# A change to a kernel

A Trainium2 kernel in Tile for eight cores. Each change is traced through the code before it is run; then its result is given, and at the end why.

## The inputs

From the reference program:

~~~python
kernel_name = 'mk_adj_preln_d4_adj_r2_d4028e'
~~~

The reference program's inputs, by name, type and shape, before any split over the cores:

~~~text
x: bfloat16 [3327, 256]
adj: bfloat16 [3327, 3327]
L0_gnn_W: bfloat16 [256, 256]
L0_gnn_a: bfloat16 [512, 1]
L0_gnn_wtrans: bfloat16 [512, 256]
L1_gnn_W: bfloat16 [256, 256]
L1_gnn_b: bfloat16 [256]
L2_gnn_weight: bfloat16 [256, 256]
L3_gnn_t: bfloat16 [1]
L3_gnn_weight: bfloat16 [256, 256]
~~~

## The kernel

This version passes the check below. Lines that stand in the diff are not repeated here, as marked.

~~~python
from contextlib import ExitStack
from concourse import bass, mybir
from concourse.masks import make_identity
ALU = mybir.AluOpType
ACT = mybir.ActivationFunctionType
AX = mybir.AxisListType
BF = mybir.dt.bfloat16
F32 = mybir.dt.float32
I32 = mybir.dt.int32
N = 3327
D = 256
OWN = 416
NT = 4
SZ = [112, 112, 96, 96]
OFF = [0, 112, 224, 320]
KN = [7, 7, 6, 6]
K0 = [0, 7, 14, 20]
NK = 26
TAIL = 8
SH = 2
PW = 416 + SH
EPS = 1e-5
GROUPS = [list(range(8))]
def input_shard_spec():
    return {}
def kernel(tc, ins, outs):
    nc = tc.nc
    x, adj, out = ins["x"], ins["adj"], outs[0]
    with (
        tc.sbuf_pool(name="sb", bufs=1) as sb,
        tc.sbuf_pool(name="wk", bufs=2) as wk,
        tc.psum_pool(name="ps", bufs=1) as ps,
    ):
        def acc_tile(t, shape, dt, nm):
            return ps.tile(shape, dt, name=nm, tag=f"acc{t}")
        def z_tile(shape, dt, nm):
            return ps.tile(shape, dt, name=nm, tag="z", bufs=2)
        def m_tile(shape, dt, nm):
            return ps.tile(shape, dt, name=nm, tag="m", bufs=2)
        def load_rows(eng, pid, dst, src, f, t):
            body = bass.AP(src, 0, [[NK * f, 128], [f, NK - 1], [1, f]])
            kn = KN[t] - (t == 3)
            rows = body[bass.ds(pid * 16, 16), K0[t]:K0[t] + kn, :].rearrange("p a f -> a p f")
            eng.dma_start(out=dst[0:16 * kn, t, 0:f], in_=rows)
            if t == 3:
                tail = bass.AP(src, (NK - 1) * f, [[NK * f, 127], [1, f]])
# ... lines 47 to 132 stand in the diff
                self.es = ExitStack()
                self.cc = self.es.enter_context(tc.collective(replica_groups=GROUPS, shared_outs=[dst[:]], sems=NT))
                self.inc = [0] * NT
            def view(self, t):
                return self.dst[:, K0[t]:K0[t] + KN[t], 0:self.w]
            def send(self, t, src):
                self.inc[t] = self.cc.remote_dma_broadcast_einops(
                    self.view(t), src[:SZ[t], 0:self.w], remote_sem=self.cc.sems[t],
                    repeat="R (a p) f -> S (R p) a f", sizes={"p": 16})
            def finish(self):
# ... lines 143 to 195 stand in the diff
        v2 = sb.tile([128, NK], F32, name="v2")
# ... lines 197 to 211 stand in the diff
            X = Xf.rearrange("p (P k) -> p P k", k=NK)
            Pn = sb.tile([128, 3328], BF, name="Pn")
            rm = sb.tile([128, 1], F32, name="rm")
            for t in range(NT):
                s = SZ[t]
# ... lines 217 to 223 stand in the diff
                    nc.vector.tensor_scalar(out=E[:s], in0=Xf[:s], scalar1=wh1[:s, t:t + 1], scalar2=None, op0=ALU.add)
                    nc.vector.scalar_tensor_tensor(out=Xf[:s], in0=E[:s], scalar=0.2, in1=E[:s], op0=ALU.mult, op1=ALU.max)
                    nc.vector.tensor_scalar(out=Xf[:s], in0=Xf[:s], scalar1=sgn, scalar2=None, op0=ALU.mult)
                    nc.vector.tensor_scalar(out=E[:s], in0=At, scalar1=0.0, scalar2=1.0, op0=ALU.is_gt, op1=ALU.subtract)
                    nc.vector.scalar_tensor_tensor(out=Xf[:s], in0=E[:s], scalar=1e30, in1=Xf[:s], op0=ALU.mult, op1=ALU.add)
                    nc.vector.tensor_reduce(out=rm[:s], in_=Xf[:s], axis=AX.X, op=ALU.max)
                    nc.vector.tensor_scalar(out=Xf[:s], in0=Xf[:s], scalar1=rm[:s], scalar2=None, op0=ALU.subtract)
                    nc.scalar.activation(out=Pn[:s], in_=Xf[:s], func=ACT.Exp)
# ... lines 232 to 238 stand in the diff
            nc.vector.memset(l8[:], 0.0)
            nc.vector.memset(l2[:], 0.0)
            nc.vector.memset(w1bc[:], 0.0)
            nc.vector.memset(nw2[:], 0.0)
            nc.vector.memset(rho[:], 0.0)
            nc.vector.memset(v2[:], 1.0)
            nc.vector.memset(u2[:], 1.0)
            nc.vector.memset(U2B[:, :, 1], 1.0)
        Wt = sb.tile([128, 4, D], BF, name="Wt")
        nc.sync.dma_start(out=Wt[:], in_=ins["L0_gnn_wtrans"][:, :].rearrange("(b p) f -> p b f", p=128))
        W1 = sb.tile([128, 2, D], BF, name="W1")
        nc.sync.dma_start(out=W1[:], in_=ins["L1_gnn_W"][:, :].rearrange("(b p) f -> p b f", p=128))
        W2r = sb.tile([128, 2, D], BF, name="W2r")
        nc.sync.dma_start(out=W2r[:], in_=ins["L2_gnn_weight"][:, :].rearrange("(b p) f -> p b f", p=128))
        W3 = sb.tile([128, 2, D], BF, name="W3")
        nc.sync.dma_start(out=W3[:], in_=ins["L3_gnn_weight"][:, :].rearrange("(b p) f -> p b f", p=128))
        b1 = sb.tile([128, D], BF, name="b1")
# ... lines 256 to 289 stand in the diff
            s = SZ[t]
            for sg, P, h in ((0, MP, rxA), (1, MM, hM)):
# ... lines 292 to 316 stand in the diff
                else:
                    nc.vector.tensor_scalar(out=gp[:, d, :], in0=rho[:], scalar1=v1[:, k:k + 1], scalar2=v2[:, k:k + 1], op0=ALU.mult, op1=ALU.max)
            nc.vector.tensor_tensor(out=MM[:, kk, SH:], in0=sw[:], in1=PM[:, bass.ds(flag, 1), kk, SH:].rearrange("p o k i -> p (o k) i"), op=ALU.min)
            nc.vector.tensor_tensor(out=MP[:, kk, SH:], in0=gp[:], in1=MP[:, kk, SH:], op=ALU.mult)
            if k0 < NK - TAIL:
# ... lines 322 to 346 stand in the diff
            nc.vector.bn_stats(out=st[:s], in_=xr[:s, t, :])
            m2 = wk.tile([128, 2], F32, name="m2", bufs=4)
            nc.vector.bn_aggr(out=m2[:s], in_=st[:s])
            return m2
        def norm_relu(t, m2, bias, dst):
            s = SZ[t]
            lv = wk.tile([128, 3], F32, name="lv")
            nc.scalar.activation(out=lv[:s, 0:1], in_=m2[:s, 1:2], func=ACT.Ln, bias=epst[:s])
            kw = {} if bias is None else {"bias": bias}
            nc.scalar.activation(out=lv[:s, 1:2], in_=lv[:s, 0:1], func=ACT.Exp, scale=-0.5, **kw)
            nc.vector.tensor_scalar(out=lv[:s, 2:3], in0=m2[:s, 0:1], scalar1=lv[:s, 1:2], scalar2=-1.0, op0=ALU.mult, op1=ALU.mult)
# ... lines 358 to 384 stand in the diff
            nc.vector.scalar_tensor_tensor(out=zz[:s], in0=z[:s, 1, :], scalar=rec[:s, t, 1:2], in1=u[:s], op0=ALU.mult, op1=ALU.add)
            ez = wk.tile([128, D], F32, name="ez")
# ... lines 387 to 401 stand in the diff
            seen = set()
            def passes(tj, ti):
                s = SZ[ti]
                for k in range(K0[tj], K0[tj] + KN[tj]):
                    for b in range(2):
                        nc.tensor.matmul(ac[ti][:, b, :s], lhsT=rx[:, k, b * 128:(b + 1) * 128], rhs=T[:, k, OFF[ti]:OFF[ti] + s], start=(ti not in seen), stop=(k == K0[3] + KN[3] - 1), skip_group_check=True)
                        seen.add(ti)
            for ti in range(NT):
                passes(0, ti)
            passes(1, 0), passes(1, 1), passes(2, 0), passes(3, 0)
            if extra:
                for t in range(NT):
                    extra(t)
            passes(2, 1)
            finish(0, ac)
            passes(3, 1)
            passes(1, 2)
            finish(1, ac)
            passes(2, 2), passes(3, 2)
            passes(1, 3)
            finish(2, ac)
            passes(2, 3), passes(3, 3)
            finish(3, ac)
        def project(t, ac, W, extra=None):
            s = SZ[t]
            yt = wk.tile([128, 4, 112], BF, name="yt")
            if extra is None:
                nc.scalar.copy(yt[:, 0, :s], ac[t][:, 0, :s])
                nc.vector.tensor_copy(yt[:, 1, :s], ac[t][:, 1, :s])
            else:
                nc.vector.scalar_tensor_tensor(out=yt[:, 0:2, :s], in0=ac[t][:, :, :s], scalar=ts[:], in1=extra, op0=ALU.mult, op1=ALU.add)
            z = z_tile([128, D], F32, "z")
            for b in range(2):
                nc.tensor.matmul(z[:s, :], lhsT=yt[:, b, :s], rhs=W[:, b, :], start=(b == 0), stop=(b == 1))
            return z
        ex1 = Exchange(rxA, D)
        def finish1(t, ac):
            s = SZ[t]
            z = project(t, ac, W1)
            zz = wk.tile([128, D], F32, name="zz")
            nc.vector.scalar_tensor_tensor(out=zz[:s], in0=z[:s], scalar=dis[:s, t:t + 1], in1=b1[:s], op0=ALU.mult, op1=ALU.add)
            nc.vector.scalar_tensor_tensor(out=xr[:s, t, :], in0=zz[:s], scalar=0.0, in1=xr[:s, t, :], op0=ALU.max, op1=ALU.add)
            m2 = stats(t)
            m = outgoing("mine2")
            nc.vector.tensor_scalar(out=m[:s, :], in0=xr[:s, t, :], scalar1=m2[:s, 0:1], scalar2=None, op0=ALU.is_gt)
            ex1.send(t, m)
        layer("a1", rxB, finish1)
        ex1.finish()
        W2 = sb.tile([128, 2, D], BF, name="W2")
        pw2 = m_tile([128, 2, D], BF, "pw2")
        for ob in range(2):
            for db in range(2):
                nc.tensor.matmul(pw2[:, db, ob * 128:(ob + 1) * 128], lhsT=sg2[:, ob, db * 128:(db + 1) * 128], rhs=idb[:], is_transpose=True, start=True, stop=True)
        nc.scalar.copy(W2[:], pw2[:])
        ex2 = Exchange(rxB, D)
        mine3 = []
        def finish2(t, ac):
            s = SZ[t]
            z = project(t, ac, W2)
            nc.vector.scalar_tensor_tensor(out=xr[:s, t, :], in0=z[:s], scalar=0.0, in1=xr[:s, t, :], op0=ALU.max, op1=ALU.add)
            m2 = stats(t)
            m = outgoing("mine3")
            norm_relu(t, m2, None, m[:s, :])
            ex2.send(t, m)
            mine3.append(m)
        layer("a2", rxA, finish2)
        ex2.finish()
        hT = [None] * NT
        def own_part(t):
            s = SZ[t]
            ph = m_tile([128, 2, 112], BF, "ph")
            for b in range(2):
                nc.tensor.matmul(ph[:, b, :s], lhsT=mine3[t][:s, b * 128:(b + 1) * 128], rhs=idb[:s, :s], is_transpose=True, start=True, stop=True)
            hT[t] = sb.tile([128, 2, 112], BF, name=f"hT{t}")
            nc.scalar.activation(out=hT[t][:, :, :s], in_=ph[:, :, :s], func=ACT.Copy, scale=omt[:])
        ex3 = Exchange(rxA, D)
        def finish3(t, ac):
            s = SZ[t]
            z = project(t, ac, W3, hT[t][:, :, :s])
            m = outgoing("mine4")
            nc.vector.tensor_tensor(out=m[:s, :], in0=z[:s], in1=xr[:s, t, :], op=ALU.add)
            ex3.send(t, m)
        layer("a3", rxB, finish3, own_part)
        ex3.finish()
        body = bass.AP(out, 0, [[NK * D, 128], [D, NK - 1], [1, D]])
        for t in range(NT):
            kn = KN[t] - (t == 3)
            nc.sync.dma_start(out=body[:, K0[t]:K0[t] + kn, :], in_=rxA[:, K0[t]:K0[t] + kn, 0:D])
        tail = bass.AP(out, (NK - 1) * D, [[NK * D, 127], [1, D]])
        nc.sync.dma_start(out=tail, in_=rxA[:127, NK - 1, 0:D])
~~~

## The check

Each version is built for the chip and then run in the instruction-level simulator with its race detector on. The run must end, and the outputs must be finite and agree with the reference within bounds. A version can fail by a data race, a semaphore race, a deadlock, NaN or inf, wrong values, a read of memory that it has not written, or a refusal by the build. The simulator fills memory that was never written with NaN and refuses most reads of bytes that still belong to an earlier tile. Tile gives a tile its slot at its first write; tiles of one tag take their slots in the order in which the code first writes them, while other ready work may be reordered; a deadlock over slots is found when the kernel is built.

## Change 1, to the kernel above

~~~diff
--- before.py
+++ after.py
@@ -47,86 +47,56 @@
                 last = (pid * OWN + (OWN - 1)) % N
                 eng.dma_start(out=dst[80:95, t, 0:f], in_=tail[bass.ds(pid * 16, 15), :])
                 eng.dma_start(out=dst[95:96, t, 0:f], in_=src[bass.ds(last, 1), :])
+        front = ExitStack()
+        front.enter_context(tc.manual_schedule())
         W0 = sb.tile([128, 2, D], BF, name="W0")
         abc = sb.tile([128, 2, D], BF, name="abc")
         xin = sb.tile([128, NT, D], BF, name="xin")
         A = sb.tile([128, NT, 3328], BF, name="A")
+        warm = sb.tile([128, 512], BF, name="warm")
+        idf = sb.tile([128, 128], F32, name="idf")
+        idb = sb.tile([128, 128], BF, name="idb")
+        epst = sb.tile([128, 1], F32, name="epst")
+        m1t = sb.tile([128, 1], F32, name="m1t")
+        onesA = sb.tile([128, 32], BF, name="onesA")
+        U2B = sb.tile([128, NK, 32], BF, name="U2B")
+        sel = sb.tile([128, 2], F32, name="sel")
+        mv = sb.tile([128, NT, 2], F32, name="mv")
+        T = sb.tile([128, NK, OWN], BF, name="T")
+        PM = sb.tile([128, 2, NK, PW], BF, name="PM")
+        MP, MM = PM[:, 0], PM[:, 1]
+        rxA = sb.tile([128, NK, D + 2], BF, name="rxA")
+        rxB = sb.tile([128, NK, D], BF, name="rxB")
+        hM = sb.tile([128, NK, D], BF, name="hM")
+        nc.vector.memset(warm[:], 0.0)
         nc.gpsimd.memset(A[:, :, N:N + 1], 0.0)
         pid_a = nc.scalar.partition_id()
         pid_s = nc.sync.partition_id()
+        load_rows(nc.sync, pid_s, A, adj, N, 0)
+        nc.sync.dma_start(out=W0[:], in_=ins["L0_gnn_W"][:, :].rearrange("(b p) f -> p b f", p=128))
+        nc.sync.dma_start(out=abc[:], in_=ins["L0_gnn_a"][:, :].rearrange("(w f) o -> (o w) f", w=2).partition_broadcast(128))
         for t in range(NT):
             load_rows(nc.scalar, pid_a, xin, x, D, t)
+        for t in range(1, NT):
             load_rows(nc.sync, pid_s, A, adj, N, t)
-        nc.gpsimd.dma_start(out=W0[:], in_=ins["L0_gnn_W"][:, :].rearrange("(b p) f -> p b f", p=128))
-        nc.gpsimd.dma_start(out=abc[:], in_=ins["L0_gnn_a"][:, :].rearrange("(w f) o -> (o w) f", w=2).partition_broadcast(128))
         nc.scalar.preload_act_table_set("natural_log_exp_and_others")
-        warm = sb.tile([128, 512], BF, name="warm")
-        nc.gpsimd.memset(warm[:], 0.0)
         def keep_warm(n):
             w = z_tile([128, 512], F32, "warmup")
             for _ in range(n):
                 nc.tensor.matmul(w[:], lhsT=warm[:, 0:128], rhs=warm[:], start=True, stop=True)
-        keep_warm(10)
-        idf = sb.tile([128, 128], F32, name="idf")
+        keep_warm(9)
         make_identity(nc, idf[:])
-        idb = sb.tile([128, 128], BF, name="idb")
-        nc.vector.tensor_copy(idb[:], idf[:])
-        epst = sb.tile([128, 1], F32, name="epst")
         nc.vector.memset(epst[:], EPS)
-        m1t = sb.tile([128, 1], F32, name="m1t")
         nc.vector.memset(m1t[:], -1.0)
-        onesA = sb.tile([128, 32], BF, name="onesA")
         nc.vector.memset(onesA[:], 0.0)
         nc.vector.memset(onesA[:, 0:1], 1.0)
-        U2B = sb.tile([128, NK, 32], BF, name="U2B")
+        nc.vector.memset(mv[:], 1.0)
+        nc.vector.tensor_copy(idb[:], idf[:])
+        nc.vector.tensor_reduce(out=sel[:], in_=idf[:].rearrange("p (c m) -> p m c", m=32)[:, 0:2, :], axis=AX.X, op=ALU.add)
         nc.gpsimd.memset(U2B[:], 0.0)
-        sel = sb.tile([128, 2], F32, name="sel")
-        nc.vector.tensor_reduce(out=sel[:], in_=idf[:].rearrange("p (c m) -> p m c", m=32)[:, 0:2, :], axis=AX.X, op=ALU.add)
-        mv = sb.tile([128, NT, 2], F32, name="mv")
-        nc.vector.memset(mv[:], 1.0)
-        for t in range(NT):
-            s = SZ[t]
-            st = wk.tile([128, 6], F32, name="st")
-            nc.vector.bn_stats(out=st[:s], in_=xin[:s, t, :])
-            nc.vector.bn_aggr(out=mv[:s, t, :], in_=st[:s])
-        lnv = sb.tile([128, NT], F32, name="lnv")
-        rstd = sb.tile([128, NT], F32, name="rstd")
-        nmr = sb.tile([128, NT], F32, name="nmr")
-        for h in (slice(0, 2), slice(2, 4)):
-            nc.scalar.activation(out=lnv[:, h], in_=mv[:, h, 1], func=ACT.Ln, bias=epst[:])
-            nc.scalar.activation(out=rstd[:, h], in_=lnv[:, h], func=ACT.Exp, scale=-0.5)
-            nc.vector.scalar_tensor_tensor(out=nmr[:, h], in0=mv[:, h, 0], scalar=-1.0, in1=rstd[:, h], op0=ALU.mult, op1=ALU.mult)
-        wac = sb.tile([128, 2, 2], F32, name="wac")
-        for b in range(2):
-            for w in range(2):
-                junk = wk.tile([128, D], F32, name="junk")
-                nc.vector.tensor_tensor_reduce(out=junk[:], in0=W0[:, b, :], in1=abc[:, w, :], scale=1.0, scalar=0.0, op0=ALU.mult, op1=ALU.add, accum_out=wac[:, b, w:w + 1])
-        wab = sb.tile([128, 2, D], F32, name="wab")
-        for w in range(2):
-            pw = m_tile([128, D], F32, "pw")
-            for b in range(2):
-                nc.tensor.matmul(pw[:, b * 128:(b + 1) * 128], lhsT=wac[:, b, w:w + 1].to_broadcast([128, 128]), rhs=idf[:], start=True, stop=True)
-            nc.scalar.copy(wab[:, w, :], pw[:])
-        nrm = sb.tile([128, 2], F32, name="nrm")
-        for w in range(2):
-            junk = wk.tile([128, D], F32, name="junka")
-            nc.scalar.activation(out=junk[:], in_=wab[:, w, :], func=ACT.Square, accum_out=nrm[:, w:w + 1])
-        lg = sb.tile([128, 2], F32, name="lg")
-        nc.vector.tensor_scalar(out=lg[:], in0=nrm[:], scalar1=1e-12, scalar2=1e12, op0=ALU.max, op1=ALU.min)
-        nc.scalar.activation(out=lg[:], in_=lg[:], func=ACT.Ln)
-        nc.scalar.activation(out=lg[:], in_=lg[:], func=ACT.Exp, scale=0.5)
-        fl = sb.tile([1, 1], I32, name="fl")
-        flf = sb.tile([1, 1], F32, name="flf")
-        nc.vector.scalar_tensor_tensor(out=flf[:], in0=lg[0:1, 0:1], scalar=0.8, in1=lg[0:1, 1:2], op0=ALU.mult, op1=ALU.add)
-        nc.vector.tensor_scalar(out=flf[:], in0=flf[:], scalar1=70.0 / 16.0, scalar2=None, op0=ALU.is_le)
-        nc.vector.tensor_scalar(out=fl[:], in0=flf[:], scalar1=0.5, scalar2=None, op0=ALU.is_lt)
-        with tc.high_priority():
-            flag = nc.values_load(fl[0:1, 0:1], min_val=0, max_val=1)
-        wh1 = sb.tile([128, NT], F32, name="wh1")
-        own2 = sb.tile([128, NT], F32, name="own2")
-        rxA = sb.tile([128, NK, D + 2], BF, name="rxA")
-        rxB = sb.tile([128, NK, D], BF, name="rxB")
-        hM = sb.tile([128, NK, D], BF, name="hM")
+        nc.gpsimd.memset(MP[:, :, 0:1], 1.0)
+        nc.gpsimd.memset(MP[:, :, 1:2], 0.0)
+        nc.gpsimd.affine_select(out=MP[:, NK - 1, 0:1], in_=MP[:, NK - 1, 0:1], compare_op=ALU.is_ge, fill=0.0, base=126, pattern=[[0, 1]], channel_multiplier=-1)
         class Exchange:
             def __init__(self, dst, w):
                 self.dst, self.w = dst, w
@@ -143,53 +113,146 @@
                 for t in range(NT):
                     self.cc.wait_inc(self.cc.sems[t], self.inc[t], acquire=[self.view(t)])
                 self.es.close()
-        ex = Exchange(rxA, D + 2)
-        for t in range(NT):
-            s = SZ[t]
-            m = wk.tile([128, D + 2], BF, name="mine0", bufs=4)
-            nc.scalar.activation(out=m[:s, 0:D], in_=xin[:s, t, :], func=ACT.Relu, scale=rstd[:s, t:t + 1], bias=nmr[:s, t:t + 1])
+        def cols(t):
+            return slice(SH + OFF[t], SH + OFF[t] + SZ[t])
+        def transposes(t, tj):
+            s = SZ[t]
+            At = A[:s, t, :].rearrange("i (P k) -> i k P", k=NK)
+            pt = acc_tile((NT * t + tj) % 4, [128, KN[tj], s], BF, f"tr{t}_{tj}")
+            for a in range(KN[tj]):
+                nc.tensor.matmul(pt[:, a, :], lhsT=At[:, K0[tj] + a, :], rhs=idb[:s, :s], is_transpose=True, start=True, stop=True)
+            return pt
+        def evac(t, tj, pt, act):
+            dst = T[:, K0[tj]:K0[tj] + KN[tj], OFF[t]:OFF[t] + SZ[t]]
+            if act:
+                nc.scalar.copy(dst, pt[:])
+            else:
+                nc.vector.tensor_copy(dst, pt[:])
+        def mask(t, tj, eng):
+            ks = slice(K0[tj], K0[tj] + KN[tj])
+            eng.tensor_scalar(out=MP[:, ks, cols(t)], in0=T[:, ks, OFF[t]:OFF[t] + SZ[t]], scalar1=0.0, scalar2=None, op0=ALU.is_gt)
+        def strip_sum(pd, k, first, final, ones, src):
+            c = k % 4
+            nc.tensor.matmul(pd[32 * c:32 * c + 32, :], lhsT=ones, rhs=src, start=first, stop=final, tile_position=(0, 32 * c), skip_group_check=True)
+        def stat(t):
+            st = wk.tile([128, 6], F32, name="st")
+            nc.vector.bn_stats(out=st[:SZ[t]], in_=xin[:SZ[t], t, :])
+            nc.vector.bn_aggr(out=mv[:SZ[t], t, :], in_=st[:SZ[t]])
+        lnv = sb.tile([128, NT], F32, name="lnv")
+        rstd = sb.tile([128, NT], F32, name="rstd")
+        nmr = sb.tile([128, NT], F32, name="nmr")
+        mine0 = [wk.tile([128, D + 2], BF, name="mine0", bufs=4) for _ in range(NT)]
+        wh1 = sb.tile([128, NT], F32, name="wh1")
+        own2 = sb.tile([128, NT], F32, name="own2")
+        wab = sb.tile([128, 2, D], F32, name="wab")
+        def normalise(t):
+            h = slice(t, t + 2)
+            nc.scalar.activation(out=lnv[:, h], in_=mv[:, h, 1], func=ACT.Ln, bias=epst[:])
+            nc.scalar.activation(out=rstd[:, h], in_=lnv[:, h], func=ACT.Exp, scale=-0.5)
+            nc.vector.scalar_tensor_tensor(out=nmr[:, h], in0=mv[:, h, 0], scalar=-1.0, in1=rstd[:, h], op0=ALU.mult, op1=ALU.mult)
+        def h0(t):
+            s = SZ[t]
+            nc.scalar.activation(out=mine0[t][:s, 0:D], in_=xin[:s, t, :], func=ACT.Relu, scale=rstd[:s, t:t + 1], bias=nmr[:s, t:t + 1])
+        def dot(t, w, out):
+            s = SZ[t]
             junk = wk.tile([128, D], F32, name="junk")
-            nc.vector.tensor_tensor_reduce(out=junk[:s], in0=m[:s, 0:D], in1=wab[:s, 1, :], scale=1.0, scalar=0.0, op0=ALU.mult, op1=ALU.add, accum_out=own2[:s, t:t + 1])
+            nc.vector.tensor_tensor_reduce(out=junk[:s], in0=mine0[t][:s, 0:D], in1=wab[:s, w, :], scale=1.0, scalar=0.0, op0=ALU.mult, op1=ALU.add, accum_out=out[:s, t:t + 1])
+        def second(t):
+            s, m = SZ[t], mine0[t]
+            dot(t, 1, own2)
             nc.vector.tensor_copy(m[:s, D:D + 1], own2[:s, t:t + 1])
             nc.vector.tensor_tensor(out=m[:s, D + 1:D + 2], in0=own2[:s, t:t + 1], in1=m[:s, D:D + 1], op=ALU.subtract)
-            ex.send(t, m)
-            junk = wk.tile([128, D], F32, name="junk")
-            nc.vector.tensor_tensor_reduce(out=junk[:s], in0=m[:s, 0:D], in1=wab[:s, 0, :], scale=1.0, scalar=0.0, op0=ALU.mult, op1=ALU.add, accum_out=wh1[:s, t:t + 1])
+        ex = Exchange(rxA, D + 2)
+        stat(0)
+        wac = sb.tile([128, 2, 2], F32, name="wac")
+        for b in range(2):
+            for w in range(2):
+                junk = wk.tile([128, D], F32, name="junk")
+                nc.vector.tensor_tensor_reduce(out=junk[:], in0=W0[:, b, :], in1=abc[:, w, :], scale=1.0, scalar=0.0, op0=ALU.mult, op1=ALU.add, accum_out=wac[:, b, w:w + 1])
+        stat(1)
+        normalise(0)
+        h0(0)
+        p0 = [transposes(0, tj) for tj in range(2)]
+        pws = []
+        for w in (1, 0):
+            pw = m_tile([128, D], F32, "pw")
+            for b in range(2):
+                nc.tensor.matmul(pw[:, b * 128:(b + 1) * 128], lhsT=wac[:, b, w:w + 1].to_broadcast([128, 128]), rhs=idf[:], start=True, stop=True)
+            pws.append(pw)
+            if w == 1:
+                nc.scalar.copy(wab[:, w, :], pw[:])
+        p0 += [transposes(0, tj) for tj in range(2, 4)]
+        h0(1)
+        nc.scalar.copy(wab[:, 0, :], pws[1][:])
+        for tj in range(3):
+            evac(0, tj, p0[tj], True)
+        mask(0, 0, nc.gpsimd)
+        second(0)
+        second(1)
+        evac(0, 3, p0[3], False)
+        mask(0, 1, nc.vector), mask(0, 2, nc.vector), mask(0, 3, nc.vector)
+        ex.send(0, mine0[0])
+        ex.send(1, mine0[1])
+        stat(2)
+        stat(3)
+        normalise(2)
+        p1 = [transposes(1, tj) for tj in range(4)]
+        keep_warm(1)
+        h0(2)
+        h0(3)
+        for tj in range(3):
+            evac(1, tj, p1[tj], True)
+        nrm = sb.tile([128, 2], F32, name="nrm")
+        lg = sb.tile([128, 2], F32, name="lg")
+        fl = sb.tile([1, 1], I32, name="fl")
+        flf = sb.tile([1, 1], F32, name="flf")
+        for w in range(2):
+            junk = wk.tile([128, D], F32, name="junka")
+            nc.scalar.activation(out=junk[:], in_=wab[:, w, :], func=ACT.Square, accum_out=nrm[:, w:w + 1])
+        dot(0, 0, wh1)
+        dot(1, 0, wh1)
+        second(2)
+        second(3)
+        nc.vector.tensor_scalar(out=lg[:], in0=nrm[:], scalar1=1e-12, scalar2=1e12, op0=ALU.max, op1=ALU.min)
+        nc.scalar.activation(out=lg[:], in_=lg[:], func=ACT.Ln)
+        nc.scalar.activation(out=lg[:], in_=lg[:], func=ACT.Exp, scale=0.5)
+        ex.send(2, mine0[2])
+        ex.send(3, mine0[3])
         ex.finish()
+        evac(1, 3, p1[3], False)
+        mask(1, 0, nc.vector), mask(1, 1, nc.vector), mask(1, 2, nc.vector), mask(1, 3, nc.vector)
+        nc.vector.scalar_tensor_tensor(out=flf[:], in0=lg[0:1, 0:1], scalar=0.8, in1=lg[0:1, 1:2], op0=ALU.mult, op1=ALU.add)
+        nc.vector.tensor_scalar(out=flf[:], in0=flf[:], scalar1=70.0 / 16.0, scalar2=None, op0=ALU.is_le)
+        nc.vector.tensor_scalar(out=fl[:], in0=flf[:], scalar1=0.5, scalar2=None, op0=ALU.is_lt)
+        p2 = [transposes(2, tj) for tj in range(4)]
+        keep_warm(1)
+        for tj in range(3):
+            evac(2, tj, p2[tj], True)
+        flag = nc.values_load(fl[0:1, 0:1], min_val=0, max_val=1)
+        dot(2, 0, wh1)
+        dot(3, 0, wh1)
         w1bc = sb.tile([128, OWN], F32, name="w1bc")
+        rho = sb.tile([128, OWN], BF, name="rho")
         pb = m_tile([128, OWN], F32, "pb")
         for t in range(NT):
             s = SZ[t]
             nc.tensor.matmul(pb[:, OFF[t]:OFF[t] + s], lhsT=wh1[:s, t:t + 1].to_broadcast([s, 128]), rhs=idf[:s, :s], start=True, stop=True)
+        p3 = [transposes(3, tj) for tj in range(4)]
+        evac(2, 3, p2[3], False)
+        mask(2, 0, nc.vector), mask(2, 1, nc.vector), mask(2, 2, nc.vector), mask(2, 3, nc.vector)
         nc.vector.tensor_copy(w1bc[:], pb[:])
-        rho = sb.tile([128, OWN], BF, name="rho")
-        nc.scalar.activation(out=rho[:], in_=w1bc[:], func=ACT.Exp, scale=0.8)
-        T = sb.tile([128, NK, OWN], BF, name="T")
-        PM = sb.tile([128, 2, NK, PW], BF, name="PM")
-        MP, MM = PM[:, 0], PM[:, 1]
-        nc.gpsimd.memset(MP[:, :, 0:1], 1.0)
-        nc.gpsimd.memset(MP[:, :, 1:2], 0.0)
-        nc.gpsimd.affine_select(out=MP[:, NK - 1, 0:1], in_=MP[:, NK - 1, 0:1], compare_op=ALU.is_ge, fill=0.0, base=126, pattern=[[0, 1]], channel_multiplier=-1)
-        def cols(t):
-            return slice(SH + OFF[t], SH + OFF[t] + SZ[t])
-        g = 0
-        for t in range(NT):
-            s = SZ[t]
-            cs = slice(OFF[t], OFF[t] + s)
-            At = A[:s, t, :].rearrange("i (P k) -> i k P", k=NK)
-            for tj in range(NT):
-                ks = slice(K0[tj], K0[tj] + KN[tj])
-                pt = acc_tile(g % 4, [128, KN[tj], s], BF, f"tr{g}")
-                for a in range(KN[tj]):
-                    nc.tensor.matmul(pt[:, a, :], lhsT=At[:, K0[tj] + a, :], rhs=idb[:s, :s], is_transpose=True, start=True, stop=True)
-                if g % 2 == 0:
-                    nc.scalar.copy(T[:, ks, cs], pt[:])
-                else:
-                    nc.vector.tensor_copy(T[:, ks, cs], pt[:])
-                g += 1
-                nc.vector.tensor_scalar(out=MP[:, ks, cols(t)], in0=T[:, ks, cs], scalar1=0.0, scalar2=None, op0=ALU.is_gt)
-            if t < 3:
-                keep_warm(2)
+        nc.scalar.activation(out=rho[:], in_=pb[:], func=ACT.Exp, scale=0.8)
+        evac(3, 0, p3[0], True)
+        evac(3, 1, p3[1], False)
+        mask(3, 0, nc.vector)
+        evac(3, 2, p3[2], True)
+        evac(3, 3, p3[3], False)
+        mask(3, 1, nc.vector)
+        mask(3, 2, nc.vector)
+        mask(3, 3, nc.vector)
+        pdr = m_tile([128, OWN], F32, "pdr")
+        for k in range(NK):
+            strip_sum(pdr, k, k < 4, k >= NK - 4, onesA[:], T[:, k, :])
         wh2 = sb.tile([128, NK], F32, name="wh2")
         nw2 = sb.tile([128, NK], F32, name="nw2")
         v1 = sb.tile([128, NK], F32, name="v1")
@@ -197,15 +260,19 @@
         u2 = sb.tile([128, NK], F32, name="u2")
         l8 = sb.tile([128, NK], F32, name="l8")
         l2 = sb.tile([128, NK], F32, name="l2")
-        for t in range(NT):
+        def column_factors(t):
             ks = slice(K0[t], K0[t] + KN[t])
-            nc.vector.tensor_tensor(out=wh2[:, ks], in0=rxA[:, ks, D], in1=rxA[:, ks, D + 1], op=ALU.add)
+            nc.gpsimd.tensor_tensor(out=wh2[:, ks], in0=rxA[:, ks, D], in1=rxA[:, ks, D + 1], op=ALU.add)
+            nc.gpsimd.tensor_scalar(out=nw2[:, ks], in0=wh2[:, ks], scalar1=-0.8, scalar2=None, op0=ALU.mult)
+            nc.scalar.activation(out=U2B[:, ks, 1], in_=wh2[:, ks], func=ACT.Exp, scale=-0.2)
             nc.scalar.activation(out=v1[:, ks], in_=wh2[:, ks], func=ACT.Exp)
             nc.scalar.activation(out=v2[:, ks], in_=wh2[:, ks], func=ACT.Exp, scale=0.2)
-            nc.scalar.activation(out=U2B[:, ks, 1], in_=wh2[:, ks], func=ACT.Exp, scale=-0.2)
-            nc.vector.tensor_copy(u2[:, ks], U2B[:, ks, 1])
-            for dst, c in ((nw2, -0.8), (l8, 0.8), (l2, 0.2)):
+            nc.gpsimd.tensor_copy(u2[:, ks], U2B[:, ks, 1])
+            for dst, c in ((l8, 0.8), (l2, 0.2)):
                 nc.gpsimd.tensor_scalar(out=dst[:, ks], in0=wh2[:, ks], scalar1=c, scalar2=None, op0=ALU.mult)
+        for t in range(NT):
+            column_factors(t)
+        front.close()
         with tc.If(flag > 0):
             E = rxB[:].rearrange("p k f -> p (k f)").bitcast(F32)
             Xf = hM[:].rearrange("p k f -> p (k f)").bitcast(F32)
@@ -217,7 +284,7 @@
                 At = A[:s, t, :]
                 for sgn, dst in ((1.0, MP), (-1.0, MM)):
                     for k in range(0, NK, 2):
-                        pz = m_tile([128, 2, 128], F32, "pz")
+                        pz = z_tile([128, 2, 128], F32, "pz")
                         for d in range(2):
                             nc.tensor.matmul(pz[:, d, :], lhsT=wh2[:, k + d:k + d + 1].to_broadcast([128, 128]), rhs=idf[:], start=True, stop=True)
                         nc.scalar.copy(X[:, :, k:k + 2].rearrange("p P k -> p k P"), pz[:])
@@ -232,7 +299,7 @@
                     nc.vector.scalar_tensor_tensor(out=Pn[:s], in0=At, scalar=0.0, in1=Pn[:s], op0=ALU.is_gt, op1=ALU.mult)
                     Pv = Pn[:s].rearrange("i (P k) -> i k P", k=NK)
                     for tj in range(NT):
-                        pz = m_tile([128, KN[tj], s], BF, "pzb")
+                        pz = z_tile([128, KN[tj], s], BF, "pzb")
                         for a in range(KN[tj]):
                             nc.tensor.matmul(pz[:, a, :], lhsT=Pv[:, K0[tj] + a, :], rhs=idb[:s, :s], is_transpose=True, start=True, stop=True)
                         nc.vector.tensor_copy(dst[:, K0[tj]:K0[tj] + KN[tj], cols(t)], pz[:])
@@ -256,34 +323,36 @@
         nc.sync.dma_start(out=b1[:], in_=ins["L1_gnn_b"][:].unsqueeze(0).partition_broadcast(128))
         tsb = sb.tile([128, 1], BF, name="tsb")
         nc.sync.dma_start(out=tsb[:], in_=ins["L3_gnn_t"][:].unsqueeze(0).partition_broadcast(128))
-        def strip_sum(pd, k, first, final, ones, src):
-            c = k % 4
-            nc.tensor.matmul(pd[32 * c:32 * c + 32, :], lhsT=ones, rhs=src, start=first, stop=final, tile_position=(0, 32 * c), skip_group_check=True)
-        def to_columns(nm, pd):
+        body0 = ExitStack()
+        body0.enter_context(tc.manual_schedule())
+        def spread(nm, pd):
             ds = wk.tile([128, OWN], F32, name="ds")
             nc.vector.tensor_copy(ds[:, 0:224], pd[:, 0:224])
             nc.scalar.copy(ds[:, 224:OWN], pd[:, 224:OWN])
-            res = sb.tile([128, NT, 2], F32, name="res" + nm)
+            return ds
+        def to_columns(nm, ds):
             pr = m_tile([128, NT, 2], F32, "pr" + nm)
-            nc.gpsimd.memset(res[:], 1.0)
             for t in range(NT):
                 nc.tensor.matmul(pr[:SZ[t], t, :], lhsT=ds[:, OFF[t]:OFF[t] + SZ[t]], rhs=sel[:], start=True, stop=True)
+            return pr
+        def collect(nm, pr, res):
             nc.vector.tensor_copy(res[:112, 0:2, :], pr[:112, 0:2, :])
             nc.vector.tensor_copy(res[:96, 2:4, :], pr[:96, 2:4, :])
-            return res
-        pdr = m_tile([128, OWN], F32, "pdr")
-        for k in range(NK):
-            strip_sum(pdr, k, k < 4, k >= NK - 4, onesA[:], T[:, k, :])
-        rs = to_columns("r", pdr)
+        rs = sb.tile([128, NT, 2], F32, name="rs")
+        dsum = sb.tile([128, NT, 2], F32, name="dsum")
         lnd = sb.tile([128, NT], F32, name="lnd")
-        nc.gpsimd.tensor_scalar(out=lnd[:], in0=rs[:, :, 0], scalar1=1e-30, scalar2=None, op0=ALU.max)
-        nc.scalar.activation(out=lnd[:], in_=lnd[:], func=ACT.Ln)
         neg = sb.tile([128, NT], F32, name="neg")
-        nc.gpsimd.tensor_scalar(out=neg[:], in0=rs[:, :, 0], scalar1=0.0, scalar2=-1e30, op0=ALU.is_le, op1=ALU.mult)
-        nc.vector.scalar_tensor_tensor(out=lnd[:], in0=lnd[:], scalar=-0.5, in1=neg[:], op0=ALU.mult, op1=ALU.add)
         dis = sb.tile([128, NT], F32, name="dis")
-        nc.scalar.activation(out=dis[:], in_=lnd[:], func=ACT.Exp)
         xr = sb.tile([128, NT, D], F32, name="xr")
+        rec = sb.tile([128, NT, 2], F32, name="rec")
+        emp = sb.tile([128, NT], F32, name="emp")
+        sg2 = sb.tile([128, 2, D], BF, name="sg2")
+        Wd = sb.tile([128, 2, D], BF, name="Wd")
+        ts = sb.tile([128, 1], F32, name="ts")
+        omt = sb.tile([128, 1], F32, name="omt")
+        cb = sb.tile([128, D], BF, name="cb")
+        nc.gpsimd.memset(rs[:], 1.0)
+        nc.gpsimd.memset(dsum[:], 1.0)
         accs = [acc_tile(t, [128, 4, SZ[t] + (SH if t == 0 else 0)], F32, f"y{t}") for t in range(NT)]
         Y0 = [SH, 0, 0, 0]
         def att(k, t):
@@ -292,25 +361,18 @@
                 lo = 0 if (t == 0 and sg == 0) else Y0[t]
                 for b in range(2):
                     nc.tensor.matmul(accs[t][:, 2 * sg + b, lo:Y0[t] + s], lhsT=h[:, k, b * 128:(b + 1) * 128], rhs=P[:, k, SH + OFF[t] - Y0[t] + lo:SH + OFF[t] + s], start=(k == 0 and b == 0 and sg == 0), stop=(k == NK - 1), skip_group_check=True)
-        pdd = None
-        dk = 0
-        def row_sums(upto):
-            for k in range(dk, upto):
-                strip_sum(pdd, k, k < 4, False, onesA[:], MP[:, k, SH:])
-                strip_sum(pdd, k, False, k >= NK - 4, U2B[:, k, :], MM[:, k, SH:])
-            return upto
         for k0 in range(0, NK, 2):
             kk = slice(k0, k0 + 2)
             sw = wk.tile([128, 2, OWN], BF, name="sw", bufs=3)
             gp = wk.tile([128, 2, OWN], BF, name="gp", bufs=3)
             for d in range(2):
                 k = k0 + d
+                nc.scalar.activation(out=sw[:, d, :], in_=w1bc[:], func=ACT.Exp, scale=-0.8, bias=nw2[:, k:k + 1])
                 if k % 4 == 3:
                     nc.scalar.activation(out=hM[:, k, :], in_=rxA[:, k, 0:D], func=ACT.Copy, scale=u2[:, k:k + 1])
                 else:
                     nc.gpsimd.tensor_scalar(out=hM[:, k, :], in0=rxA[:, k, 0:D], scalar1=u2[:, k:k + 1], scalar2=None, op0=ALU.mult)
-                nc.scalar.activation(out=sw[:, d, :], in_=w1bc[:], func=ACT.Exp, scale=-0.8, bias=nw2[:, k:k + 1])
-                if k % 4 == 1:
+                if k % 4 == 1 and k > 1:
                     rl = wk.tile([128, OWN], F32, name="rl")
                     nc.scalar.activation(out=rl[:], in_=w1bc[:], func=ACT.Relu, scale=0.8, bias=l8[:, k:k + 1])
                     nc.scalar.activation(out=gp[:, d, :], in_=rl[:], func=ACT.Exp, bias=l2[:, k:k + 1])
@@ -322,25 +384,28 @@
                 for k in (k0, k0 + 1):
                     for t in range(NT):
                         att(k, t)
+            if k0 == 4:
+                dsr = spread("r", pdr)
+            if k0 == 6:
+                prr = to_columns("r", dsr)
+            if k0 == 10:
+                collect("r", prr, rs)
+                nc.vector.tensor_scalar(out=lnd[:], in0=rs[:, :, 0], scalar1=1e-30, scalar2=None, op0=ALU.max)
+                nc.vector.tensor_scalar(out=neg[:], in0=rs[:, :, 0], scalar1=0.0, scalar2=-1e30, op0=ALU.is_le, op1=ALU.mult)
         pdd = m_tile([128, OWN], F32, "pdd")
-        dk = row_sums(NK)
-        sg2 = sb.tile([128, 2, D], BF, name="sg2")
+        for k in range(NK):
+            strip_sum(pdd, k, k < 4, False, onesA[:], MP[:, k, SH:])
+            strip_sum(pdd, k, False, k >= NK - 4, U2B[:, k, :], MM[:, k, SH:])
+        nc.scalar.activation(out=lnd[:], in_=lnd[:], func=ACT.Ln)
+        nc.vector.scalar_tensor_tensor(out=lnd[:], in0=lnd[:], scalar=-0.5, in1=neg[:], op0=ALU.mult, op1=ALU.add)
+        nc.scalar.activation(out=dis[:], in_=lnd[:], func=ACT.Exp)
         nc.scalar.activation(out=sg2[:], in_=W2r[:], func=ACT.Sign)
         nc.scalar.mul(Wt[:, 2:4, :], Wt[:, 2:4, :], -1.0)
-        Wd = sb.tile([128, 2, D], BF, name="Wd")
         nc.gpsimd.tensor_tensor(out=Wd[:], in0=Wt[:, 0:2, :], in1=Wt[:, 2:4, :], op=ALU.add)
         for t in range(NT):
             nc.gpsimd.tensor_scalar(out=xr[:SZ[t], t, :], in0=xin[:SZ[t], t, :], scalar1=1.0, scalar2=None, op0=ALU.subtract)
-        ts = sb.tile([128, 1], F32, name="ts")
         nc.gpsimd.tensor_copy(ts[:], tsb[:])
-        omt = sb.tile([128, 1], F32, name="omt")
         nc.gpsimd.tensor_scalar(out=omt[:], in0=ts[:], scalar1=-1.0, scalar2=1.0, op0=ALU.mult, op1=ALU.add)
-        dsum = to_columns("d", pdd)
-        rec = sb.tile([128, NT, 2], F32, name="rec")
-        nc.vector.scalar_tensor_tensor(out=rec[:], in0=dsum[:], scalar=0.0, in1=dsum[:], op0=ALU.is_equal, op1=ALU.add)
-        nc.vector.reciprocal(rec[:], rec[:])
-        emp = sb.tile([128, NT], F32, name="emp")
-        nc.vector.tensor_scalar(out=emp[:], in0=dsum[:, :, 0], scalar1=0.0, scalar2=None, op0=ALU.is_equal)
         def stats(t):
             s = SZ[t]
             st = wk.tile([128, 6], F32, name="st")
@@ -358,27 +423,35 @@
             nc.scalar.activation(out=dst, in_=xr[:s, t, :], func=ACT.Relu, scale=lv[:s, 1:2], bias=lv[:s, 2:3])
         def outgoing(nm):
             return wk.tile([128, D], BF, name=nm, tag="mine", bufs=8)
-        cb = sb.tile([128, D], BF, name="cb")
-        def finish0(t, ex):
-            s = SZ[t]
-            y0 = Y0[t]
+        zs, yts, m2s = {}, {}, {}
+        def tail0(t, ks):
+            for k in ks:
+                att(k, t)
+        def take0(t):
+            s, y0 = SZ[t], Y0[t]
             yt = wk.tile([128, 4, 112], BF, name="yt")
-            nc.scalar.copy(yt[:, 0:2, :s], accs[t][:, 0:2, y0:y0 + s])
-            nc.vector.tensor_copy(yt[:, 2:4, :s], accs[t][:, 2:4, y0:y0 + s])
-            if t == 0:
-                hm = wk.tile([128, 2], BF, name="hm")
-                nc.vector.tensor_scalar(out=hm[:], in0=accs[0][:, 0:2, 0], scalar1=1.0 / N, scalar2=None, op0=ALU.mult)
-                pc = m_tile([128, D], F32, "pc")
-                for b in range(2):
-                    nc.tensor.matmul(pc[:], lhsT=hm[:, b:b + 1].to_broadcast([128, 128]), rhs=Wd[:, b, :], start=(b == 0), stop=(b == 1))
-                nc.scalar.copy(cb[:], pc[:])
+            nc.scalar.copy(yt[:, 2:4, :s], accs[t][:, 2:4, y0:y0 + s])
+            nc.vector.tensor_copy(yt[:, 0:2, :s], accs[t][:, 0:2, y0:y0 + s])
+            yts[t] = yt
+        def mean_row():
+            hm = wk.tile([128, 2], BF, name="hm")
+            nc.vector.tensor_scalar(out=hm[:], in0=accs[0][:, 0:2, 0], scalar1=1.0 / N, scalar2=None, op0=ALU.mult)
+            pc = m_tile([128, D], F32, "pc")
+            for b in range(2):
+                nc.tensor.matmul(pc[:], lhsT=hm[:, b:b + 1].to_broadcast([128, 128]), rhs=Wd[:, b, :], start=(b == 0), stop=(b == 1))
+            nc.scalar.copy(cb[:], pc[:])
+        def project0(t):
+            s, yt = SZ[t], yts[t]
+            z = z_tile([128, 2, D], F32, "z0")
             dg = wk.tile([128, 112], BF, name="dg")
             nc.vector.tensor_scalar(out=dg[:s, :s], in0=idb[:s, :s], scalar1=emp[:s, t:t + 1], scalar2=None, op0=ALU.mult)
-            z = z_tile([128, 2, D], F32, "z0")
             for sg in (1, 0):
                 for b in range(2):
                     nc.tensor.matmul(z[:s, sg, :], lhsT=yt[:, 2 * sg + b, :s], rhs=Wt[:, 2 * sg + b, :], start=(b == 0), stop=(b == 1 and sg == 1), skip_group_check=True)
             nc.tensor.matmul(z[:s, 0, :], lhsT=dg[:s, :s], rhs=cb[:s, :], start=False, stop=True, skip_group_check=True)
+            zs[t] = z
+        def combine0(t):
+            s, z = SZ[t], zs[t]
             u = wk.tile([128, D], F32, name="u")
             nc.scalar.activation(out=u[:s], in_=z[:s, 0, :], func=ACT.Identity, scale=rec[:s, t, 0:1], bias=1.0)
             zz = wk.tile([128, D], F32, name="zz")
@@ -387,15 +460,45 @@
             nc.scalar.activation(out=ez[:s], in_=zz[:s], func=ACT.Exp, bias=m1t[:s])
             nc.vector.scalar_tensor_tensor(out=zz[:s], in0=ez[:s], scalar=1.0, in1=zz[:s], op0=ALU.min, op1=ALU.max)
             nc.vector.tensor_tensor(out=xr[:s, t, :], in0=zz[:s], in1=xr[:s, t, :], op=ALU.add)
+        def emit0(t):
+            s = SZ[t]
             m2 = stats(t)
             m = outgoing("mine1")
             norm_relu(t, m2, lnd[:s, t:t + 1], m[:s, :])
             ex.send(t, m)
         ex = Exchange(rxB, D)
-        for t in range(NT):
-            for k in range(NK - TAIL, NK):
-                att(k, t)
-            finish0(t, ex)
+        early, late = range(NK - TAIL, NK - TAIL // 2), range(NK - TAIL // 2, NK)
+        tail0(0, early), tail0(0, late)
+        take0(0)
+        dsd = spread("d", pdd)
+        tail0(1, early)
+        prd = to_columns("d", dsd)
+        collect("d", prd, dsum)
+        nc.vector.scalar_tensor_tensor(out=rec[:], in0=dsum[:], scalar=0.0, in1=dsum[:], op0=ALU.is_equal, op1=ALU.add)
+        nc.vector.reciprocal(rec[:], rec[:])
+        nc.vector.tensor_scalar(out=emp[:], in0=dsum[:, :, 0], scalar1=0.0, scalar2=None, op0=ALU.is_equal)
+        mean_row()
+        project0(0)
+        tail0(1, late)
+        combine0(0)
+        take0(1)
+        emit0(0)
+        tail0(2, early)
+        project0(1)
+        tail0(2, late)
+        combine0(1)
+        take0(2)
+        emit0(1)
+        tail0(3, early)
+        project0(2)
+        tail0(3, late)
+        combine0(2)
+        take0(3)
+        emit0(2)
+        project0(3)
+        combine0(3)
+        emit0(3)
+        body0.close()
         ex.finish()
         def layer(nm, rx, finish, extra=None):
             ac = [acc_tile(t, [128, 2, 112], F32, f"{nm}{t}") for t in range(NT)]
~~~

### Trace

1. Hunks in order.
 - Front: `tc.manual_schedule()` is entered. Constants, T, PM and rx buffers are declared early, loads are reordered, `warm` is cleared on VectorE, and the mask pads move up.
 - Phase 0 is split into `stat`, `normalise`, `h0`, `dot`, `second`, `transposes`, `evac` and `mask`. Tags touched include acc0..3, m, z, junk, mine0.
 - `pdr` is summed before the If. `column_factors` moves its adds to GpSimd.
 - The If takes `pz` and `pzb` from tag z instead of m.
 - `body0` is a second manual region. `to_columns` splits into `spread`, `to_columns` and `collect`.
 - The k loop gains steps at k0 = 4, 6 and 10; the `gp` branch excludes k = 1.
 - The tail loop's `att` calls become `tail0`, and `finish0` splits into `take0`, `mean_row`, `project0`, `combine0` and `emit0`.

2. First writes in the front. Does any moved read precede its writer? `normalise(0)` reads `mv[:, 0:2, 1]` on 128 partitions. `memset(mv[:], 1.0)` covers them, and `stat(0)`, `stat(1)` overwrite the first 112. `idb` is copied after `make_identity`, and `sel` reads `idf` after it. `transposes(0, 0)` reads A through column 3327, which `memset(A[:, :, N:N + 1], 0.0)` writes; the DMA writes the other 3327. All of these have writers in the text above them.

3. wab indices. `for w in (1, 0)` appends w = 1 first, so `pws[1]` is w = 0 and `wab[:, 0, :]` gets it. `second` uses `dot(t, 1, own2)` after the copy of `wab[:, 1]`; `dot(0, 0, wh1)` comes after the copy of `wab[:, 0]`. Each `mine0[t]` is written by `h0(t)` before its dot: h0(0) and h0(1) precede `second(0)`, `second(1)`, and h0(2), h0(3) precede `second(2)`, `second(3)`. With bufs=4 the four tiles coexist. The indices agree.

4. Tag m, two slots. First writes in order, up to pc: pw(1), pw(0), pb, pdr, prr, pdd, prd, pc. Would an m tile in the If block behind it? `pz` and `pzb` now use z, whose earlier tiles are warmups with no reader, so the If does not need m. prr (k0 = 6) takes pb's slot, released by `w1bc` and `rho`. pdd takes pdr's slot, read out at k0 = 4. prd takes prr's, emptied by `collect` at k0 = 10. pc takes pdd's, after `dsd = spread("d", pdd)`. Each release is written before the next use.

5. Tags acc0..3, one slot each. `(NT * t + tj) % 4` equals tj. For t = 1, `evac(0, 0..3)` all precede `p1`. For t = 2, `evac(1, 0..2)` and `evac(1, 3, ...)` precede `p2`. For t = 3, `p3 = [transposes(3, tj) ...]` comes before `evac(2, 3, p2[3], False)`. So the first write of p3[3] stands in the text ahead of the read that frees acc3. Is this a cycle?
 PE stops at transposes(3, 3) for the VectorE evacuation. VectorE ahead of it has `dot(2, 0, wh1)` and `dot(3, 0, wh1)`, which need mine0 and wab, plus the earlier flf chain. `evac(2, 3)` itself needs p2[3], issued on PE earlier. None needs p3. PE's pb matmuls stand before p3 and need only the dots. By engine queues there is no cycle. If `manual_schedule` fixed one global order across engines, the slot would never be free at that point and the build would stop. Its definition is not printed, and the Trainium skill does not say; what the skill's overview states is that each engine has its own instruction stream. This stays an open risk.

6. Then accs t = 0..3 reuse acc0..3 after the `evac(3, *)` calls, which are in the front. The largest accumulator is 4 x 114 x 4 = 1824 bytes, one bank.

7. flag. `fl` is written on VectorE from `lg`, whose Ln and Exp stand earlier on ScalarE. `values_load` follows. `ex.finish()` stands ahead, but every `ex.send` stands ahead of it, so no core withholds a send behind its own wait.

8. pdr sums: k = 0..3 start quadrants 0..3, k = 22..25 stop them; k = 13 lands in quadrant 1. The PSUM page has `first_mm` clear one bank in the written quadrants, so four starts in different quadrants do not disturb each other. T is complete: the sixteen evacs precede. MP is complete too, with `mask` called for all sixteen (t, tj).

9. Engine rules. GpSimd's new operands are `mask(0, 0, nc.gpsimd)` (T to MP), wh2, nw2 and u2, all SBUF, satisfying the rule that GpSimd cannot touch PSUM. `rho` now reads pb in PSUM on ScalarE while VectorE copies the same bank to `w1bc`; two engines reading one bank collide on the chip, but Tile serialises same-bank pairs within one tensor, so that pair is ordered.

10. k loop. At k = 1 `gp` takes the else branch, with rho, v1 and v2 written. At k0 = 0, `sw` needs nw2 and w1bc, both set. At k0 = 16 the atts run k = 16, 17 (< 18). Early is 18..21 and late 22..25, so every t gets all 26 k, in rising order. The start flag is only at k = 0, b = 0, sg = 0, unchanged.

11. Tail order. `yt` has two buffers: take0(0), take0(1), then project0(0) is already issued, so take0(2) finds yt0 free; take0(3) follows project0(2), and yt1 was freed by project0(1). z has two slots: z0 for t = 2 follows `combine0(0)`. `cb` is written by `mean_row` before project0(0), and `Wd` before that. `emp` and `rec` follow `collect("d", ...)`, with `dsum` preset to 1.0 for rows 96..127. `lnd` passes from max (k0 = 10) through Ln to the -0.5 form before emit0. The values match the old formulas.

12. Context nesting. `ex = Exchange(rxB, D)` opens a collective inside body0, and `body0.close()` comes before `ex.finish()`, so these two contexts do not nest. They are separate ExitStacks and Python accepts it; what the builder makes of it is not printed. All four sends precede the close and the waits follow it, so the data order holds.

13. Weighing. No value, memory or semaphore fault follows from the printed lines. The riskiest new access is the p3[3] write into acc3 ahead of `evac(2, 3, p2[3], False)`; the VectorE queue reaches that line without needing p3, which closes it if engines keep separate orders. Forecast: a pass, with a slot deadlock at build as the main alternative.

Verdict before the run: it passes the check (chance of passing: 66 in 100).

### Result

The version passed the check.

## Why change 1 passed

A near version deadlocked:

~~~text
concourse.bass_interp.DeadlockException: Deadlock detected!
Tile pz_516 (needed by I-513, BassTileConditionalBlock from kernel.py::276) is waiting for a slot of tag 'm' of pool 'ps' (bufs=2); only 1 of that tag's slots is held (by pdr_446), but this control-flow block can't start until as many are free as its body uses.
If the tiles on a line above must be live at the same time, raise bufs= for their tag or give some of them another tag.
Core 0, ins I-1319, InstActivation from kernel.py::370 deadlocked waiting for instruction I-1279, InstMemset from kernel.py::309 to complete in instruction I-1319
[cut]
~~~

From that version to this one:

~~~diff
--- before.py
+++ after.py
@@ -285,5 +285,5 @@
                 for sgn, dst in ((1.0, MP), (-1.0, MM)):
                     for k in range(0, NK, 2):
-                        pz = m_tile([128, 2, 128], F32, "pz")
+                        pz = z_tile([128, 2, 128], F32, "pz")
                         for d in range(2):
                             nc.tensor.matmul(pz[:, d, :], lhsT=wh2[:, k + d:k + d + 1].to_broadcast([128, 128]), rhs=idf[:], start=True, stop=True)
@@ -300,5 +300,5 @@
                     Pv = Pn[:s].rearrange("i (P k) -> i k P", k=NK)
                     for tj in range(NT):
-                        pz = m_tile([128, KN[tj], s], BF, "pzb")
+                        pz = z_tile([128, KN[tj], s], BF, "pzb")
                         for a in range(KN[tj]):
                             nc.tensor.matmul(pz[:, a, :], lhsT=Pv[:, K0[tj] + a, :], rhs=idb[:s, :s], is_transpose=True, start=True, stop=True)
~~~

The fragile place is `pdr`, a tag m tile that stays live across the `tc.If(flag > 0)` block. Its 26 `strip_sum` matmuls stand before the block; its only reader, `spread("r", pdr)`, stands after it, at `k0 == 4`. Tag m has `bufs=2`.

In the near version the If body took `pz` and `pzb` from tag m. The message gives the deciding rule: the block "can't start until as many are free as its body uses", while one slot "is held (by pdr_446)". The body there used both slots. The slot that `pb` leaves is therefore not enough, and `pdr` is released only by code behind the block.

The lines that prevent this are `pz = z_tile([128, 2, 128], F32, "pz")` and `pz = z_tile([128, KN[tj], s], BF, "pzb")`. Tag z, also `bufs=2`, holds only the three earlier `keep_warm` tiles, which nothing reads, so both its slots come free before the block.

In the kernel before the change the body did use tag m. What protected it was that `pdr` was allocated after the If, and that `pw` and `pb` had their last readers before it.

The wait of I-1319 on I-1279 in the message is a consequence. Counted by the diff's line numbers, line 309 is `nc.vector.memset(nw2[:], 0.0)` inside the block that cannot start, and line 370 is the `sw` activation behind it, which takes `nw2` as its bias.

On a chip. No chip run of this version is shown, and a pass in the simulator leaves that open.

The trace in hindsight. The forecast was right. Step 4 decided it: it found `pdr` live across the If and closed the doubt with `pz` and `pzb` on z. It did not state the counting rule, which the message supplies.

False: step 9, "GpSimd's new operands are ... nw2": the loop `((nw2, -0.8), (l8, 0.8), (l2, 0.2))` already ran on `nc.gpsimd`. False: step 2, "transposes(0, 0) reads A through column 3327": it reads columns 26P + k for k = 0..6 only, up to 3308. Column 3327 is k = 25, which `transposes(t, 3)` reads; the memset still stands ahead of it, so the conclusion holds. Misweighted, though not shown false by the run: step 13, "The riskiest new access is the p3[3] write"; the near version broke at `pdr` and the If.

The pass settles step 5's doubt about one global order, and step 12's about nesting. Both rested on a guess about the builder. Steps 7 and 12 speak of waits; as called here, with only `acquire=`, `cc.wait_inc` itself holds no engine.

To carry over. When a PSUM tile's writers move ahead of a `tc.If` while its reader stays behind it, check whether the If's body takes tiles of the same tag, and count the slots still free against those the whole body uses.
